# A change to a kernel

A Trainium2 kernel in Tile. Each change is traced through the code before it is run; then its result is given, and at the end why.

## The inputs

The reference program's inputs, by name, type and shape:

~~~text
L0_attn_x: float32 [1, 2048, 512]
L0_attn_Wq: float32 [2048, 512]
L0_attn_Wk: float32 [512, 512]
L0_attn_Wv: float32 [512, 512]
L0_attn_Wo: float32 [512, 2048]
L0_ffn_w_cls: float32 [64, 512]
L0_ffn_bias: float32 [64]
L0_ffn_w_gate_up: float32 [32, 512, 512]
L0_ffn_w_down: float32 [32, 256, 512]
~~~

## The kernel

This version passes the check below.

~~~python
from contextlib import ExitStack
import concourse.bass as bass
import concourse.tile as tile
from concourse import mybir
from concourse.bass import ts
from concourse.masks import make_identity
from concourse._compat import with_exitstack
F32 = mybir.dt.float32
I32 = mybir.dt.int32
BF16 = mybir.dt.bfloat16
AF = mybir.ActivationFunctionType
ALU = mybir.AluOpType
AX = mybir.AxisListType
PSUM = bass.MemoryType.PSUM
DRAM = bass.MemoryType.DRAM
P = 128
S = 2048
D = 512
H = 16
G = 4
R = H // G
HD = 128
SB = 512
NSB = S // SB
NC = SB // P
KD = D // P
E = 32
EZ = 64
TOPK = 8
CAP = 256
Q = 4
NQ = E // Q
SL = P // Q
C2 = SL + P
NCOL = NQ + 2 * E
FI = 256
NU = 10
AHEAD_W = 5
SCALE = 1.5
BIG = 16384.0
NONE = 4096
LISTED = S // P - 2
NS = P * NCOL
XW = D + E
XR = S + P
@with_exitstack
def linattn_moe(
    ctx: ExitStack,
    tc: tile.TileContext,
    x: bass.AP,
    wqT: bass.AP,
    wkT: bass.AP,
    wvT: bass.AP,
    woT: bass.AP,
    wcT: bass.AP,
    bias: bass.AP,
    wgu: bass.AP,
    wdn: bass.AP,
    cosT: bass.AP,
    sinT: bass.AP,
    out: bass.AP,
):
    nc = tc.nc
    dram = ctx.enter_context(tc.tile_pool(name="dram", bufs=1, space=DRAM))
    const = ctx.enter_context(tc.tile_pool(name="const", bufs=1))
    rows = dram.tile([XR, XW], F32, name="rows")
    acc = dram.tile([XR, D], F32, name="acc")
    slots = [dram.tile([NS, 1], I32, name=f"slots{k}") for k in range(TOPK)]
    recip = [[dram.tile([R, SL, P], F32, name=f"recip_{sb}_{g}") for g in range(G)] for sb in range(NSB)]
    ident = const.tile([P, P], F32, name="ident")
    make_identity(nc, ident)
    causal = const.tile([P, P], F32, name="causal")
    nc.gpsimd.memset(causal, 1.0)
    nc.gpsimd.affine_select(
        out=causal, in_=causal, compare_op=ALU.is_ge, fill=0.0, base=0,
        pattern=[[1, P]], channel_multiplier=-1,
    )
    before = const.tile([P, P], F32, name="before")
    nc.gpsimd.memset(before, 1.0)
    nc.gpsimd.affine_select(
        out=before, in_=before, compare_op=ALU.is_gt, fill=0.0, base=0,
        pattern=[[1, P]], channel_multiplier=-1,
    )
    ones = const.tile([P, P], F32, name="ones")
    nc.gpsimd.memset(ones, 1.0)
    pick = const.tile([P, NC, SL], F32, name="pick")
    nc.gpsimd.memset(pick, 0.0)
    for c in range(NC):
        nc.gpsimd.memset(pick[:, c, c : c + 1], 1.0)
    zend = const.tile([P, G], F32, name="zend")
    mhalf = const.tile([P, NC], F32, name="mhalf")
    nc.gpsimd.memset(mhalf, -0.5)
    off_e = const.tile([P, E], F32, name="off_e")
    nc.gpsimd.iota(off_e, pattern=[[-1, NQ], [-SL * NCOL, Q]], base=int(BIG), channel_multiplier=0,
                   allow_small_or_imprecise_dtypes=True)
    off_2 = const.tile([P, E], F32, name="off_2")
    nc.gpsimd.iota(off_2, pattern=[[1 - 2 * Q, NQ], [SL * NCOL - 2, Q]], base=SL * NCOL - NQ,
                   channel_multiplier=0, allow_small_or_imprecise_dtypes=True)
    places = const.tile([P, SL], F32, name="places")
    nc.gpsimd.iota(places, pattern=[[1, SL]], base=0, channel_multiplier=0,
                   allow_small_or_imprecise_dtypes=True)
    tok2 = const.tile([P, S // P, 2], BF16, name="tok2")
    nc.gpsimd.iota(tok2[:, :, 0], pattern=[[0, S // P]], base=0, channel_multiplier=1,
                   allow_small_or_imprecise_dtypes=True)
    nc.gpsimd.iota(tok2[:, :, 1], pattern=[[1, S // P]], base=-NONE // P, channel_multiplier=0,
                   allow_small_or_imprecise_dtypes=True)
    held = const.tile([P, NQ, 2], F32, name="held")
    nc.gpsimd.memset(held, 0.0)
    nobody_f = const.tile([P, NQ], F32, name="nobody_f")
    nc.gpsimd.iota(nobody_f, pattern=[[0, NQ]], base=S, channel_multiplier=1,
                   allow_small_or_imprecise_dtypes=True)
    bits = const.tile([P, E // 2], F32, name="bits")
    nc.gpsimd.memset(bits[:, 0:1], 1.0)
    for i in (1, 2, 4, 8):
        nc.gpsimd.tensor_scalar(bits[:, i : 2 * i], bits[:, :i], float(2 ** i), None, ALU.mult)
    mine = const.tile([P, Q], F32, name="mine")
    nc.gpsimd.memset(mine, 0.0)
    for j in range(Q):
        nc.gpsimd.memset(mine[ts(j, SL), j : j + 1], 1.0)
    tok = const.tile([P, S // P], I32, name="tok")
    nc.gpsimd.iota(tok, pattern=[[P, S // P]], base=0, channel_multiplier=1)
    nobody = const.tile([P, NCOL], I32, name="nobody")
    nc.gpsimd.iota(nobody, pattern=[[0, NCOL]], base=S, channel_multiplier=1)
    selcum = const.tile([P, E], F32, name="selcum")
    nc.gpsimd.memset(selcum, 0.0)
    bias_r = const.tile([P, EZ], F32, name="bias_r")
    wc = const.tile([P, KD, EZ], F32, name="wc")
    idx = const.tile([P, 2 * E], I32, name="idx")
    idx_8b = const.tile([P, TOPK, NQ], I32, name="idx_8b")
    idx_m_f = const.tile([P, NQ], F32, name="idx_m_f")
    ai_last = const.tile([P, TOPK], I32, name="ai_last")
    flags = const.tile([P, 4], I32, name="flags")
    slots_v = [t.rearrange("(p j) o -> p (j o)", p=P) for t in slots]
    units = ctx.enter_context(tc.tile_pool(name="units", bufs=NU))
    weights = {}
    more_units = []
    def load_pair(i):
        home = units if i % 5 < 3 else more_units[0]
        tag = "unit" if home is units else "more"
        for e in (2 * i, 2 * i + 1):
            gu = home.tile([P, KD, 2, FI // P, P], F32, tag=tag, name=f"gu_{e}")
            nc.sync.dma_start(out=gu.rearrange("p k a c f -> p k (a c f)"),
                              in_=wgu[e].rearrange("(k p) f -> p k f", p=P))
            weights[e] = gu
        dn = home.tile([P, 2, FI // P, D], F32, tag=tag, name=f"dn_{i}")
        for j in range(2):
            nc.sync.dma_start(out=dn[:, j], in_=wdn[2 * i + j].rearrange("(k p) f -> p k f", p=P))
            weights[2 * i + j] = weights[2 * i + j], dn[:, j]
    def list_further(ch, ai):
        for k in range(TOPK):
            nc.gpsimd.indirect_dma_start(
                out=slots[k][:, :],
                out_offset=bass.IndirectOffsetOnAxis(ap=ai[:, k : k + 1], axis=0),
                in_=tok[:, ch : ch + 1],
                in_offset=None,
                bounds_check=NS - 1,
                oob_is_err=False,
            )
    with ExitStack() as ph:
        wts = ph.enter_context(tc.tile_pool(name="wts", bufs=1))
        blk = ph.enter_context(tc.tile_pool(name="blk", bufs=2))
        xnp = ph.enter_context(tc.tile_pool(name="xnp", bufs=1))
        qkp = ph.enter_context(tc.tile_pool(name="qkp", bufs=2))
        zp = ph.enter_context(tc.tile_pool(name="zp", bufs=1))
        rdp = ph.enter_context(tc.tile_pool(name="rdp", bufs=NC))
        rowp = ph.enter_context(tc.tile_pool(name="rowp", bufs=NC))
        vap = ph.enter_context(tc.tile_pool(name="vap", bufs=NC))
        otp = ph.enter_context(tc.tile_pool(name="otp", bufs=G))
        stp = ph.enter_context(tc.tile_pool(name="stp", bufs=2))
        tmp = ph.enter_context(tc.tile_pool(name="tmp", bufs=2))
        sml = ph.enter_context(tc.tile_pool(name="sml", bufs=2))
        p_tr = ph.enter_context(tc.tile_pool(name="p_tr", bufs=2, space=PSUM))
        p_pj = ph.enter_context(tc.tile_pool(name="p_pj", bufs=2, space=PSUM))
        p_sc = ph.enter_context(tc.tile_pool(name="p_sc", bufs=1, space=PSUM))
        p_o = ph.enter_context(tc.tile_pool(name="p_o", bufs=2, space=PSUM))
        p_ms = ph.enter_context(tc.tile_pool(name="p_ms", bufs=1, space=PSUM))
        def load_row(ch, use):
            t = rowp.tile([P, D], F32, tag="row", name=f"x{use}_{ch}")
            nc.sync.dma_start(out=t, in_=x[ts(ch, P), :])
            return t
        def load_block(sb):
            xs = [load_row(sb * NC + c, "n") for c in range(NC)]
            if sb == 0:
                first_weights()
            cs = blk.tile([P, SB], F32, tag="cs", name=f"cs_{sb}")
            nc.sync.dma_start(out=cs, in_=cosT[:, ts(sb, SB)])
            sn = blk.tile([P, SB], F32, tag="sn", name=f"sn_{sb}")
            nc.sync.dma_start(out=sn, in_=sinT[:, ts(sb, SB)])
            return xs, cs, sn
        wk = units.tile([P, KD, G * HD], F32, tag="unit", name="wk")
        wv = units.tile([P, KD, G * HD], F32, tag="unit", name="wv")
        wq = [units.tile([P, KD, R * HD], F32, tag="unit", name=f"wq_{g}") for g in range(G)]
        wo = [units.tile([P, R, D], F32, tag="unit", name=f"wo_{g}") for g in range(G)]
        def first_weights():
            nc.sync.dma_start(out=wk, in_=wkT.rearrange("(k p) o -> p k o", p=P))
            nc.sync.dma_start(out=wq[0], in_=wqT[:, ts(0, R * HD)].rearrange("(k p) o -> p k o", p=P))
        blocks = {0: load_block(0)}
        nc.sync.dma_start(out=wv, in_=wvT.rearrange("(k p) o -> p k o", p=P))
        for g in range(1, G):
            nc.sync.dma_start(out=wq[g], in_=wqT[:, ts(g, R * HD)].rearrange("(k p) o -> p k o", p=P))
        for g in range(G):
            nc.sync.dma_start(out=wo[g], in_=woT[ts(g, R * HD), :].rearrange("(h p) o -> p h o", p=P))
        nc.sync.dma_start(out=wc, in_=wcT.rearrange("(k p) o -> p k o", p=P))
        nc.sync.dma_start(out=bias_r, in_=bias.to_broadcast([P, EZ]))
        def rstd_of(var, n, name):
            v = sml.tile([P, n], F32, tag=f"lnv{n}", name=f"lnv_{name}")
            nc.vector.tensor_scalar(v, var, 1e-5, None, ALU.add)
            r = sml.tile([P, n], F32, tag=f"lnr{n}", name=f"lnr_{name}")
            rstd_of.last = nc.gpsimd.tensor_tensor(r, v, mhalf[:, :n], ALU.pow)
            return r
        def norm_block(sb):
            xs, _, _ = blocks[sb]
            mv = sml.tile([P, NC, 2], F32, tag="mv4", name=f"mv_{sb}")
            for c in range(NC):
                st = sml.tile([P, 6], F32, tag="st", name=f"st_{sb}_{c}")
                nc.vector.bn_stats(st, xs[c])
                nc.vector.bn_aggr(mv[:, c, :], st)
            rstd = rstd_of(mv[:, :, 1], NC, f"{sb}")
            xT = xnp.tile([P, KD, SB], F32, tag="xT", name=f"xT_{sb}")
            for c in range(NC):
                xn = xs[c]
                nc.vector.tensor_scalar(
                    xn, xn, mv[:, c, 0:1], rstd[:, c : c + 1], ALU.subtract, ALU.mult
                )
                pt = p_tr.tile([P, KD, P], F32, tag="tr", name=f"pxt_{sb}_{c}")
                for k in range(KD):
                    nc.tensor.transpose(pt[:, k, :], xn[:, ts(k, P)], ident)
                nc.scalar.copy(xT[:, :, ts(c, P)], pt)
            return xT
        def values(sb, c, xT):
            pv = p_pj.tile([P, G, HD], F32, tag="pj", name=f"pv_{sb}_{c}")
            pvf = pv.rearrange("p g d -> p (g d)")
            for k in range(KD):
                nc.tensor.matmul(pvf, lhsT=xT[:, k, ts(c, P)], rhs=wv[:, k, :],
                                 start=(k == 0), stop=(k == KD - 1))
            va = vap.tile([P, G, HD], F32, tag="va", name=f"va_{sb}_{c}")
            nc.scalar.copy(va, pv)
            return va
        def rope_feature(dst, ps, sb, name):
            _, cs, sn = blocks[sb]
            b = tmp.tile([P, SB], F32, tag="rb", name=f"rb_{name}")
            hh = HD // 2
            nc.vector.tensor_tensor(dst, ps, cs, ALU.mult)
            nc.vector.tensor_tensor(b[:hh], ps[hh:], sn[hh:], ALU.mult)
            nc.vector.tensor_tensor(b[hh:], ps[:hh], sn[:hh], ALU.mult)
            nc.vector.tensor_tensor(dst, dst, b, ALU.add)
            nc.vector.tensor_scalar(b, dst, 0.0, None, ALU.min)
            nc.scalar.activation(b, b, AF.Exp)
            nc.vector.scalar_tensor_tensor(dst, dst, 0.0, b, ALU.max, ALU.add)
        def project(sb, g, xT):
            kT = qkp.tile([P, SB], F32, tag="kT", name=f"kT_{sb}_{g}")
            pk = p_pj.tile([P, SB], F32, tag="pj", name=f"pk_{sb}_{g}")
            for k in range(KD):
                nc.tensor.matmul(pk, lhsT=wk[:, k, ts(g, HD)], rhs=xT[:, k, :],
                                 start=(k == 0), stop=(k == KD - 1))
            rope_feature(kT, pk, sb, f"k{sb}_{g}")
            zT = zp.tile([P, SB], F32, tag="zT", name=f"zT_{sb}_{g}")
            nc.vector.tensor_tensor_scan(zT, ones[:, 0:1].to_broadcast([P, SB]), kT,
                                         zend[:, g : g + 1] if sb else 0.0, ALU.mult, ALU.add)
            if sb < NSB - 1:
                nc.scalar.copy(zend[:, g : g + 1], zT[:, SB - 1 :])
            qT = qkp.tile([P, R, SB], F32, tag="qT", name=f"qT_{sb}_{g}")
            for r in range(R):
                pq = p_pj.tile([P, SB], F32, tag="pj", name=f"pq_{sb}_{g}_{r}")
                for k in range(KD):
                    nc.tensor.matmul(pq, lhsT=wq[g][:, k, ts(r, HD)], rhs=xT[:, k, :],
                                     start=(k == 0), stop=(k == KD - 1))
                rope_feature(qT[:, r, :], pq, sb, f"q{sb}_{g}_{r}")
            pd = p_tr.tile([P, P], F32, tag="tr", name=f"pd_{sb}_{g}")
            for c in range(NC):
                cc = ts(c, P)
                qz = tmp.tile([P, R, P], F32, tag="qz", name=f"qz_{sb}_{g}_{c}")
                nc.vector.tensor_tensor(qz, qT[:, :, cc], zT[:, cc].unsqueeze(1).to_broadcast([P, R, P]),
                                        ALU.mult)
                for r in range(R):
                    nc.tensor.matmul(pd[ts(r, SL)], lhsT=pick[:, c, :], rhs=qz[:, r, :],
                                     start=(c == 0), stop=(c == NC - 1))
            rd = sml.tile([P, P], F32, tag="rd", name=f"rd_{sb}_{g}")
            nc.vector.tensor_scalar(rd, pd, 1e-6, None, ALU.add)
            nc.vector.reciprocal(rd, rd)
            nc.sync.dma_start(out=recip[sb][g].rearrange("r m t -> (r m) t"), in_=rd)
            rds = []
            for c in range(NC):
                t = rdp.tile([P, R, P], F32, tag="rds", name=f"rds_{sb}_{g}_{c}")
                nc.sync.dma_start(out=t, in_=recip[sb][g][:, c, :].unsqueeze(0).to_broadcast([P, R, P]))
                rds.append(t)
            return kT, qT, rds
        state = [None] * G
        def attend(sb, g, c, proj, va, oT):
            kT, qT, rds = proj
            n = f"{sb}_{g}_{c}"
            cc = ts(c, P)
            psc = p_sc.tile([P, R, P], F32, tag="sc", name=f"psc_{n}")
            nc.tensor.matmul(psc, lhsT=kT[:, cc], rhs=qT[:, :, cc], start=True, stop=True)
            at = tmp.tile([P, R, P], F32, tag="at", name=f"at_{n}")
            nc.vector.tensor_tensor(at, psc, causal.unsqueeze(1).to_broadcast([P, R, P]), ALU.mult)
            old = state[g]
            po = p_o.tile([P, R, P], F32, tag="o", name=f"po_{n}")
            if old is not None:
                nc.tensor.matmul(po, lhsT=old, rhs=qT[:, :, cc], start=True, stop=False)
            nc.tensor.matmul(po, lhsT=va[:, g, :], rhs=at, start=(old is None), stop=True)
            nc.vector.tensor_tensor(oT[:, :, cc], po, rds[c], ALU.mult)
            if sb < NSB - 1 or c < NC - 1:
                pk = p_tr.tile([P, HD], F32, tag="tr", name=f"pk_{n}")
                nc.tensor.transpose(pk, kT[:, cc], ident)
                kk = tmp.tile([P, HD], F32, tag="kk", name=f"kk_{n}")
                nc.scalar.copy(kk, pk)
                pst = p_ms.tile([P, HD], F32, tag="ms", name=f"pst_{n}")
                nc.tensor.matmul(pst, lhsT=kk, rhs=va[:, g, :], start=True, stop=True)
                new = stp.tile([P, HD], F32, tag=f"st{g}", name=f"state_{n}")
                if old is None:
                    nc.vector.tensor_copy(new, pst)
                else:
                    nc.vector.tensor_tensor(new, pst, old, ALU.add)
                state[g] = new
        def output(sb, c, oTs, between=None):
            ch = sb * NC + c
            x1 = load_row(ch, "1")
            px = p_pj.tile([P, D], F32, tag="pj", name=f"px_{ch}")
            for h in range(H):
                if between is not None and h == H // 2:
                    between()
                nc.tensor.matmul(px, lhsT=oTs[h // R][:, h % R, ts(c, P)], rhs=wo[h // R][:, h % R, :],
                                 start=(h == 0), stop=(h == H - 1))
            nc.vector.tensor_tensor(x1, px, x1, ALU.add)
            nc.scalar.dma_start(out=acc[ts(ch, P), :], in_=x1)
            st = sml.tile([P, 6], F32, tag="st", name=f"st2_{ch}")
            nc.vector.bn_stats(st, x1)
            mv = sml.tile([P, 2], F32, tag="mv", name=f"mv2_{ch}")
            nc.vector.bn_aggr(mv, st)
            rstd = rstd_of(mv[:, 1:2], 1, f"2_{ch}")
            xw = tmp.tile([P, XW], F32, tag="xw", name=f"xw_{ch}")
            nc.vector.tensor_scalar(xw[:, :D], x1, mv[:, 0:1], rstd, ALU.subtract, ALU.mult)
            return xw
        def route(ch, xw):
            pt = p_tr.tile([P, KD, P], F32, tag="tr", name=f"prt_{ch}")
            for k in range(KD):
                nc.tensor.transpose(pt[:, k, :], xw[:, ts(k, P)], ident)
            xrT = tmp.tile([P, KD, P], F32, tag="qz", name=f"xrT_{ch}")
            nc.scalar.copy(xrT, pt)
            pl = p_ms.tile([P, EZ], F32, tag="ms", name=f"pl_{ch}")
            for k in range(KD):
                nc.tensor.matmul(pl, lhsT=xrT[:, k, :], rhs=wc[:, k, :],
                                 start=(k == 0), stop=(k == KD - 1))
            nmx = sml.tile([P, 1], F32, tag="nmx", name=f"nmx_{ch}")
            nc.vector.tensor_reduce(nmx, pl, AX.X, ALU.max, negate=True)
            sc = sml.tile([P, EZ], F32, tag="scr", name=f"scr_{ch}")
            nc.scalar.activation(sc, pl, AF.Exp, bias=nmx)
            sm = sml.tile([P, 1], F32, tag="sm", name=f"sm_{ch}")
            nc.vector.tensor_reduce(sm, sc, AX.X, ALU.add)
            nc.vector.reciprocal(sm, sm)
            nc.vector.tensor_scalar(sc, sc, sm, None, ALU.mult)
            sb_ = sml.tile([P, EZ], F32, tag="sbias", name=f"sbias_{ch}")
            nc.vector.tensor_tensor(sb_, sc, bias_r, ALU.add)
            t8 = sml.tile([P, TOPK], F32, tag="t8", name=f"t8_{ch}")
            nc.vector.max(out=t8, in_=sb_)
            rest = sml.tile([P, EZ], F32, tag="rest", name=f"rest_{ch}")
            nc.vector.match_replace(out=rest, in_to_replace=t8, in_values=sb_, imm_value=-3.0e38)
            sel = sml.tile([P, EZ], F32, tag="sel", name=f"sel_{ch}")
            nc.vector.tensor_tensor(sel, sb_, rest, ALU.not_equal)
            nc.vector.tensor_tensor(sc, sc, sel, ALU.mult)
            ws = sml.tile([P, 1], F32, tag="ws", name=f"ws_{ch}")
            nc.vector.tensor_reduce(ws, sc, AX.X, ALU.add)
            nc.vector.tensor_scalar(ws, ws, 1e-20, None, ALU.add)
            nc.vector.reciprocal(ws, ws)
            nc.vector.tensor_scalar(sc, sc, ws, SCALE, ALU.mult, ALU.mult)
            wz = sml.tile([P, 1], F32, tag="wz", name=f"wz_{ch}")
            nc.vector.tensor_reduce(wz, sc[:, E:], AX.X, ALU.add)
            nc.vector.tensor_scalar(wz, wz, 1.0, None, ALU.add)
            nc.vector.tensor_scalar(xw[:, D:], sc[:, :E], wz, None, ALU.mult)
            nc.scalar.dma_start(out=rows[ts(ch, P), :], in_=xw)
            pp = p_ms.tile([P, E], F32, tag="ms", name=f"pp_{ch}")
            nc.tensor.matmul(pp, lhsT=before, rhs=sel[:, :E], start=True, stop=False)
            nc.tensor.matmul(pp, lhsT=ones, rhs=selcum, start=False, stop=True)
            nc.vector.tensor_tensor(selcum, selcum, sel[:, :E], ALU.add)
            pos = sml.tile([P, E], F32, tag="pos", name=f"pos_{ch}")
            nc.vector.tensor_copy(pos, pp)
            if ch >= LISTED:
                free = sml.tile([P, E], F32, tag="hi", name=f"free_{ch}")
                nc.vector.tensor_scalar(free, sel[:, :E], -float(NONE), float(NONE), ALU.mult, ALU.add)
                nc.vector.tensor_tensor(free, pos, free, ALU.add)
                here = tmp.tile([P, E, SL], BF16, tag="rb", name=f"here_{ch}")
                ph_ = p_ms.tile([P, NQ, 2], F32, tag="ms", name=f"ph_{ch}")
                for i in range(2):
                    es = slice(i * E // 2, (i + 1) * E // 2)
                    nc.vector.tensor_tensor(here[:, es],
                                            free[:, es].unsqueeze(2).to_broadcast([P, E // 2, SL]),
                                            places.unsqueeze(1).to_broadcast([P, E // 2, SL]), ALU.is_equal)
                    for q in range(i * NQ // 2, (i + 1) * NQ // 2):
                        nc.tensor.matmul(ph_[:, q, :],
                                         lhsT=here[:, Q * q : Q * (q + 1), :].rearrange("p e s -> p (e s)"),
                                         rhs=tok2[:, ch, :], start=True, stop=True)
                nc.vector.tensor_tensor(held, held, ph_, ALU.add)
            hi = sml.tile([P, E], F32, tag="hi", name=f"hi_{ch}")
            nc.vector.tensor_scalar(hi, pos, float(C2), float(P * NCOL - 1), ALU.is_ge, ALU.mult)
            mi = sml.tile([P, E], F32, tag="mi", name=f"mi_{ch}")
            nc.vector.scalar_tensor_tensor(mi, pos, float(SL), off_2, ALU.is_ge, ALU.mult)
            ad = sml.tile([P, E], F32, tag="ad", name=f"ad_{ch}")
            nc.vector.scalar_tensor_tensor(ad, pos, -float(NCOL), off_e, ALU.mult, ALU.add)
            nc.vector.tensor_tensor(hi, hi, mi, ALU.add)
            nc.vector.tensor_tensor(ad, ad, hi, ALU.add)
            ok = sml.tile([P, E], F32, tag="ok", name=f"ok_{ch}")
            nc.vector.scalar_tensor_tensor(ok, pos, float(CAP), sel[:, :E], ALU.is_lt, ALU.mult)
            nc.vector.tensor_tensor(ad, ad, ok, ALU.mult)
            a8 = sml.tile([P, TOPK], F32, tag="a8", name=f"a8_{ch}")
            nc.vector.max(out=a8, in_=ad)
            ai = ai_last
            if ch < S // P - 1:
                ai = sml.tile([P, TOPK], I32, tag="ai", name=f"ai_{ch}")
            nc.vector.tensor_scalar(ai, a8, -1.0, BIG, ALU.mult, ALU.add)
            return ch, ai
        def route_and_list(ch, xw):
            list_further(*route(ch, xw))
        xTs = {0: norm_block(0)}
        for t in slots_v:
            nc.gpsimd.dma_start(out=t, in_=nobody)
        zeros = tmp.tile([P, XW], F32, tag="xw", name="zeros")
        nc.gpsimd.memset(zeros, 0.0)
        nc.gpsimd.dma_start(out=rows[S:XR, :], in_=zeros)
        nc.gpsimd.dma_start(out=acc[S:XR, :], in_=zeros[:, :D])
        projs = {(0, 0): project(0, 0, xTs[0])}
        oTs = {}
        waiting = []
        for sb in range(NSB):
            last = sb == NSB - 1
            if not last:
                blocks[sb + 1] = load_block(sb + 1)
            for g in range(G):
                if g == 0:
                    vas = [values(sb, c, xTs[sb]) for c in range(NC)]
                if g + 1 < G:
                    projs[sb, g + 1] = project(sb, g + 1, xTs[sb])
                elif not last:
                    xTs[sb + 1] = norm_block(sb + 1)
                    projs[sb + 1, 0] = project(sb + 1, 0, xTs[sb + 1])
                if last and g == G - 1:
                    for i in range(2):
                        load_pair(i)
                oT = otp.tile([P, R, SB], F32, tag="oT", name=f"oT_{sb}_{g}")
                oTs[sb, g] = oT
                for c in range(NC):
                    attend(sb, g, c, projs[sb, g], vas[c], oT)
                    if g == G - 1:
                        if c != 1 and waiting:
                            route_and_list(*waiting.pop(0))
                        if c >= 1:
                            waiting.append((sb * NC + c - 1,
                                            output(sb, c - 1, [oTs[sb, i] for i in range(G)])))
            listed = []
            if last:
                for k in range(TOPK):
                    nc.sync.dma_start(out=idx_8b[:, k, :], in_=slots_v[k][:, :NQ])
                idx_m = sml.tile([P, NQ], I32, tag="idx_m", name="idx_m", bufs=1)
                nc.vector.tensor_reduce(idx_m, idx_8b.rearrange("p k c -> p c k"), AX.X, ALU.min)
                nc.vector.tensor_copy(idx_m_f, idx_m)
            xw = output(sb, NC - 1, [oTs[sb, i] for i in range(G)],
                        (lambda: listed.append(route(*waiting.pop(0)))) if last else None)
            with tc.issue_after(rstd_of.last.ins):
                for one in listed:
                    list_further(*one)
            while waiting:
                route_and_list(*waiting.pop(0))
            if last:
                route(sb * NC + NC - 1, xw)
            else:
                waiting.append((sb * NC + NC - 1, xw))
        pc = p_ms.tile([P, E], F32, tag="ms", name="pc")
        nc.tensor.matmul(pc, lhsT=ones, rhs=selcum, start=True, stop=True)
        big = sml.tile([P, 2, 2, E // 2], F32, tag="big", name="big")
        for i, n in enumerate((SL, C2)):
            nc.vector.tensor_scalar(big[:, i].rearrange("p a b -> p (a b)"), pc, float(n) + 0.5, None,
                                    ALU.is_ge)
        bigf = big.rearrange("p i a b -> p (i a) b")
        nc.vector.tensor_tensor(bigf, bigf, bits.unsqueeze(1).to_broadcast([P, 4, E // 2]), ALU.mult)
        bsum = sml.tile([P, 4], F32, tag="bsum", name="bsum")
        nc.vector.tensor_reduce(bsum, bigf, AX.X, ALU.add)
        nc.vector.tensor_copy(flags, bsum)
    more_units.append(ctx.enter_context(tc.tile_pool(name="more", bufs=6)))
    xgp = ctx.enter_context(tc.tile_pool(name="xgp", bufs=1))
    xep = ctx.enter_context(tc.tile_pool(name="xep", bufs=2))
    yp = ctx.enter_context(tc.tile_pool(name="yp", bufs=4))
    q_tr = ctx.enter_context(tc.tile_pool(name="q_tr", bufs=2, space=PSUM))
    q_gu = ctx.enter_context(tc.tile_pool(name="q_gu", bufs=2, space=PSUM))
    q_ta = ctx.enter_context(tc.tile_pool(name="q_ta", bufs=2, space=PSUM))
    q_y = ctx.enter_context(tc.tile_pool(name="q_y", bufs=2, space=PSUM))
    NF = FI // P
    M2 = CAP - C2
    EARLY = 3
    FIRST = 2
    AHEAD = Q
    idx8 = xgp.tile([P, TOPK, 2 * E], I32, name="idx8")
    idx_f = xgp.tile([P, NQ], F32, name="idx_f")
    idx_b = xgp.tile([P, NQ], I32, name="idx_b")
    idx_s = xgp.tile([P, NQ], I32, name="idx_s")
    same = xgp.tile([P, NQ, P], F32, name="same")
    _, words = nc.values_load_multi_w_load_instructions(
        flags[0:1, :], min_val=0, max_val=65535,
        skip_runtime_bounds_check_because="a sum of 16 different powers of two below 2^16",
    )
    def more(i, e):
        return (words[2 * i + e // 16] >> (e % 16)) & 1
    xg_b = [xgp.tile([P, XW], F32, name=f"xg_b{i}") for i in range(NQ)]
    xg_o = [xgp.tile([P, XW], F32, name=f"xg_o{i}") for i in range(AHEAD + 1)]
    xg_t = [xgp.tile([P, XW], F32, name=f"xg_t{i}") for i in range(AHEAD + 1)]
    for t in xg_o + xg_t:
        nc.scalar.mul(t, ident[:, 0:1].to_broadcast([P, XW]), 0.0)
    nc.vector.scalar_tensor_tensor(idx_f, held[:, :, 1], float(P), held[:, :, 0], ALU.mult, ALU.add)
    nc.vector.scalar_tensor_tensor(idx_f, idx_f, float(NONE), idx_m_f, ALU.add, ALU.min)
    nc.vector.tensor_copy(idx_b, idx_f)
    def find_same():
        dup = xep.tile([P, NQ], F32, tag="dup", name="dup")
        for i in range(NQ // Q):
            pr = q_tr.tile([P, Q, P], F32, tag="tr", name=f"pr_{i}")
            for j in range(Q):
                q = i * Q + j
                nc.tensor.matmul(pr[:, j, :], lhsT=idx_f[:, q : q + 1].to_broadcast([P, P]), rhs=ident,
                                 start=True, stop=True)
            qs = slice(i * Q, (i + 1) * Q)
            nc.vector.tensor_tensor(same[:, qs, :], pr, idx_f[:, qs].unsqueeze(2).to_broadcast([P, Q, P]),
                                    ALU.is_equal)
            later = yp.tile([P, Q, P], F32, tag="z", name=f"later_{i}", bufs=2)
            nc.vector.tensor_tensor(later, same[:, qs, :], before.unsqueeze(1).to_broadcast([P, Q, P]),
                                    ALU.mult)
            nc.vector.tensor_reduce(dup[:, qs], later, AX.X, ALU.max)
        row = xep.tile([P, NQ], F32, tag="row", name="row")
        nc.vector.tensor_tensor(row, nobody_f, idx_f, ALU.subtract)
        nc.vector.tensor_tensor(row, row, dup, ALU.mult)
        nc.vector.tensor_tensor(row, row, idx_f, ALU.add)
        nc.vector.tensor_copy(idx_s, row)
    def column(e, i):
        return idx[:, 2 * e + i : 2 * e + i + 1]
    def gather(t, i, n):
        return nc.gpsimd.indirect_dma_start(
            out=t,
            out_offset=None,
            in_=rows[:, :],
            in_offset=bass.IndirectOffsetOnAxis(ap=i, axis=0),
            bounds_check=n - 1,
            oob_is_err=False,
        )
    def gather_over(e):
        with tc.If(more(0, e)):
            gather(xg_o[e % (AHEAD + 1)], column(e, 0), S)
            gather(xg_t[e % (AHEAD + 1)], column(e, 1), S)
    def scatter(y, i):
        nc.gpsimd.indirect_dma_start(
            out=acc[:, :],
            out_offset=bass.IndirectOffsetOnAxis(ap=i, axis=0),
            in_=y,
            in_offset=None,
            bounds_check=XR - 1,
            compute_op=ALU.add,
        )
    def transposed(n, xg, xeT, m):
        pt = q_tr.tile([P, KD, P], F32, tag="tr", name=f"pe_{n}")
        for k in range(KD):
            nc.tensor.transpose(pt[:, k, :], xg[:, ts(k, P)], ident)
        nc.vector.tensor_copy(xeT, pt[:, :, :m])
    def group_up(q):
        xg = xg_b[q]
        xeT = xep.tile([P, KD, P], F32, tag="xeT_b", name=f"xeT_b{q}")
        transposed(f"b{q}", xg, xeT, P)
        wg = xep.tile([P, Q], F32, tag="wg", name=f"wg_{q}")
        nc.vector.tensor_tensor(wg, xg[:, D + Q * q : D + Q * (q + 1)], mine, ALU.mult)
        w = xep.tile([P, 1], F32, tag="w", name=f"w_{q}")
        nc.vector.tensor_reduce(w, wg, AX.X, ALU.add)
        acts = []
        for c in range(NF):
            pu = q_gu.tile([P, 2, P], F32, tag="gu", name=f"pu_b{q}_{c}")
            for k in range(KD):
                for j in range(Q):
                    nc.tensor.matmul(pu[ts(j, SL)], lhsT=xeT[:, k, ts(j, SL)],
                                     rhs=weights[Q * q + j][0][:, k, :, c, :],
                                     start=(k == 0), stop=(k == KD - 1))
            act = xep.tile([P, P], F32, tag=f"act_b{c}", name=f"act_b{q}_{c}")
            nc.scalar.activation(act, pu[:, 0, :], AF.Silu)
            nc.vector.scalar_tensor_tensor(act, act, w, pu[:, 1, :], ALU.mult, ALU.mult)
            acts.append(act)
        return acts
    def group_down(q, acts):
        py = q_y.tile([P, D], F32, tag="y", name=f"py_b{q}")
        for c, act in enumerate(acts):
            pa = q_ta.tile([P, P], F32, tag="ta", name=f"pa_{q}_{c}")
            nc.tensor.transpose(pa, act, ident)
            aT = xep.tile([P, P], F32, tag="aT_b", name=f"aT_b{q}_{c}")
            nc.scalar.copy(aT, pa)
            for j in range(Q):
                nc.tensor.matmul(py[ts(j, SL), :], lhsT=aT[:, ts(j, SL)], rhs=weights[Q * q + j][1][:, c, :],
                                 start=(c == 0), stop=(c == NF - 1))
        y = yp.tile([P, D], F32, tag="y", name=f"y_b{q}")
        nc.vector.tensor_copy(y, py)
        ps = q_y.tile([P, D], F32, tag="y", name=f"ps_{q}")
        nc.tensor.matmul(ps, lhsT=same[:, q, :], rhs=y, start=True, stop=True)
        z = yp.tile([P, D], F32, tag="z", name=f"z_{q}", bufs=2)
        if q < NQ - 1:
            nc.scalar.copy(z, ps)
            scatter(z, idx_s[:, q : q + 1])
        else:
            nc.vector.tensor_tensor(z, ps, so_far, ALU.add)
            last = nc.gpsimd.indirect_dma_start(
                out=out,
                out_offset=bass.IndirectOffsetOnAxis(ap=idx_s[:, q : q + 1], axis=0),
                in_=z,
                in_offset=None,
                bounds_check=S - 1,
                oob_is_err=False,
            )
            tc.add_manual_dep(last.ins, copied.ins.name,
                              mybir.DependencyInfo(mybir.DependencyClass.Sync, mybir.DependencyReason.DATA),
                              reason="rows of the output are written after the copy")
    def over(e, parts):
        n = f"{e}_{len(parts)}"
        m = sum(k for _, k in parts)
        xeT = xep.tile([P, KD, P + M2], F32, tag="xeT", name=f"xeT_{n}")
        at = 0
        for i, (xg, k) in enumerate(parts):
            transposed(f"{n}_{i}", xg, xeT[:, :, at : at + k], k)
            at += k
        aTs = []
        for c in range(NF):
            pu = q_gu.tile([P, 2, P + M2], F32, tag="gu", name=f"pu_{n}_{c}")
            for a in range(2):
                for k in range(KD):
                    nc.tensor.matmul(pu[:, a, :m], lhsT=weights[e][0][:, k, a, c, :], rhs=xeT[:, k, :m],
                                     start=(k == 0), stop=(k == KD - 1))
            aT = xep.tile([P, P + M2], F32, tag=f"aT{c}", name=f"aT_{n}_{c}")
            nc.scalar.activation(aT[:, :m], pu[:, 0, :m], AF.Silu)
            nc.vector.tensor_tensor(aT[:, :m], aT[:, :m], pu[:, 1, :m], ALU.mult)
            aTs.append(aT)
        at = 0
        pys = []
        for i, (xg, k) in enumerate(parts):
            pys.append(q_y.tile([P, D], F32, tag="y", name=f"py_{n}_{i}"))
        for c in range(NF):
            at = 0
            for py, (xg, k) in zip(pys, parts):
                nc.tensor.matmul(py[:k, :], lhsT=aTs[c][:, at : at + k], rhs=weights[e][1][:, c, :],
                                 start=(c == 0), stop=(c == NF - 1))
                at += k
        for i, (py, (xg, k)) in enumerate(zip(pys, parts)):
            y = yp.tile([P, D], F32, tag="y", name=f"y_{n}_{i}")
            if i:
                nc.vector.tensor_scalar(y[:k], py[:k], xg[:k, D + e : D + e + 1], None, ALU.mult)
            else:
                nc.scalar.mul(y[:k], py[:k], xg[:k, D + e : D + e + 1])
            scatter(y[:k], column(e, i)[:k])
    for i in range(2, AHEAD_W):
        load_pair(i)
    for q in range(EARLY):
        g = gather(xg_b[q], idx_b[:, q : q + 1], XR)
    with tc.issue_after(g.ins):
        list_further(S // P - 1, ai_last)
        for q in range(EARLY, NQ):
            gather(xg_b[q], idx_b[:, q : q + 1], XR)
    ahead = group_up(0)
    find_same()
    for q in range(FIRST):
        group_down(q, ahead)
        ahead = group_up(q + 1) if q + 1 < FIRST else None
    for k in range(TOPK):
        nc.scalar.dma_start(out=idx8[:, k, :], in_=slots_v[k][:, NQ:])
    nc.vector.tensor_reduce(idx, idx8.rearrange("p k c -> p c k"), AX.X, ALU.min)
    for e in range(AHEAD):
        gather_over(e)
    for q in range(NQ):
        if q < NQ - 1:
            for e in range(Q * q, E if q == NQ - 2 else Q * (q + 1)):
                if e + AHEAD < E:
                    gather_over(e + AHEAD)
                one = xg_o[e % (AHEAD + 1)], P
                two = xg_t[e % (AHEAD + 1)], M2
                with tc.If(more(0, e)):
                    with tc.If(more(1, e)) as cond:
                        over(e, [one, two])
                    with cond.Else():
                        over(e, [one])
        else:
            so_far = xg_o[0][:, :D]
            nc.gpsimd.indirect_dma_start(
                out=so_far,
                out_offset=None,
                in_=acc[:, :],
                in_offset=bass.IndirectOffsetOnAxis(ap=idx_b[:, q : q + 1], axis=0),
                bounds_check=XR - 1,
                oob_is_err=False,
            )
            copied = nc.sync.dma_start(out=out, in_=acc[:S, :])
        if ahead:
            group_down(q, ahead)
        for i in range(2 * q, 2 * q + 2):
            if i + AHEAD_W < E // 2:
                load_pair(i + AHEAD_W)
        if FIRST <= q + 1 < NQ:
            ahead = group_up(q + 1)
def _rope_tables():
    import numpy as np
    inv = np.float32(1.0) / np.power(
        np.float32(10000.0), np.arange(0, HD, 2, dtype=np.float32) / np.float32(HD)
    )
    freqs = np.outer(inv.astype(np.float32), np.arange(S, dtype=np.float32))
    cos, sin = np.cos(freqs), np.sin(freqs)
    return (
        np.ascontiguousarray(np.concatenate([cos, cos], 0), dtype=np.float32),
        np.ascontiguousarray(np.concatenate([sin, -sin], 0), dtype=np.float32),
    )
def kernel(**inputs):
    import numpy as np
    import concourse.bacc as bacc
    from concourse.bass_utils import run_bass_kernel_spmd
    given = {name: np.asarray(a) for name, a in inputs.items()}
    cosT, sinT = _rope_tables()
    arrays = {
        "x": given["L0_attn_x"].reshape(S, D),
        "wqT": given["L0_attn_Wq"].T,
        "wkT": given["L0_attn_Wk"].T,
        "wvT": given["L0_attn_Wv"].T,
        "woT": given["L0_attn_Wo"].T,
        "wcT": given["L0_ffn_w_cls"].T,
        "bias": given["L0_ffn_bias"].reshape(1, EZ),
        "wgu": given["L0_ffn_w_gate_up"],
        "wdn": given["L0_ffn_w_down"],
        "cosT": cosT,
        "sinT": sinT,
    }
    arrays = {f"in_{name}_dram": np.ascontiguousarray(a) for name, a in arrays.items()}
    nc = bacc.Bacc("TRN2", target_bir_lowering=False, num_devices=1)
    args = [
        nc.dram_tensor(name, a.shape, mybir.dt.from_np(a.dtype), kind="ExternalInput").ap()
        for name, a in arrays.items()
    ]
    args.append(nc.dram_tensor("out_0_dram", (S, D), F32, kind="ExternalOutput").ap())
    with tile.TileContext(nc) as tc:
        linattn_moe(tc, *args)
    r = run_bass_kernel_spmd(nc, [arrays], core_ids=[0])
    return r.results[0]["out_0_dram"].reshape(1, S, D)
~~~

## The check

Each version is built for the chip and then run in the instruction-level simulator with its race detector on. The run must end, and the outputs must be finite and agree with the reference within bounds. A version can fail by a data race, a semaphore race, a deadlock, NaN or inf, wrong values, a read of memory that it has not written, or a refusal by the build. The simulator fills memory that was never written with NaN and refuses most reads of bytes that still belong to an earlier tile. Tile gives a tile its slot at its first write; tiles of one tag take their slots in the order in which the code first writes them, while other ready work may be reordered; a deadlock over slots is found when the kernel is built.

## Change 1, to the kernel above

~~~diff
--- before.py
+++ after.py
@@ -19,6 +19,7 @@
 H = 16
 G = 4
 R = H // G
+T = 64
 HD = 128
 SB = 512
 NSB = S // SB
@@ -69,12 +70,7 @@
     recip = [[dram.tile([R, SL, P], F32, name=f"recip_{sb}_{g}") for g in range(G)] for sb in range(NSB)]
     ident = const.tile([P, P], F32, name="ident")
     make_identity(nc, ident)
-    causal = const.tile([P, P], F32, name="causal")
-    nc.gpsimd.memset(causal, 1.0)
-    nc.gpsimd.affine_select(
-        out=causal, in_=causal, compare_op=ALU.is_ge, fill=0.0, base=0,
-        pattern=[[1, P]], channel_multiplier=-1,
-    )
+    causal = const.tile([P, T], F32, name="causal")
     before = const.tile([P, P], F32, name="before")
     nc.gpsimd.memset(before, 1.0)
     nc.gpsimd.affine_select(
@@ -169,7 +165,8 @@
         stp = ph.enter_context(tc.tile_pool(name="stp", bufs=2))
         tmp = ph.enter_context(tc.tile_pool(name="tmp", bufs=2))
         sml = ph.enter_context(tc.tile_pool(name="sml", bufs=2))
-        p_tr = ph.enter_context(tc.tile_pool(name="p_tr", bufs=2, space=PSUM))
+        p_tr = ph.enter_context(tc.tile_pool(name="p_tr", bufs=1, space=PSUM))
+        p_st = ph.enter_context(tc.tile_pool(name="p_st", bufs=1, space=PSUM))
         p_pj = ph.enter_context(tc.tile_pool(name="p_pj", bufs=2, space=PSUM))
         p_sc = ph.enter_context(tc.tile_pool(name="p_sc", bufs=1, space=PSUM))
         p_o = ph.enter_context(tc.tile_pool(name="p_o", bufs=2, space=PSUM))
@@ -194,6 +191,14 @@
         def first_weights():
             nc.sync.dma_start(out=wk, in_=wkT.rearrange("(k p) o -> p k o", p=P))
             nc.sync.dma_start(out=wq[0], in_=wqT[:, ts(0, R * HD)].rearrange("(k p) o -> p k o", p=P))
+        upto = tmp.tile([P, P], F32, tag="kk", name="upto")
+        nc.gpsimd.memset(upto, 1.0)
+        nc.gpsimd.affine_select(
+            out=upto, in_=upto, compare_op=ALU.is_ge, fill=0.0, base=0,
+            pattern=[[1, P]], channel_multiplier=-1,
+        )
+        for a in range(P // T):
+            nc.gpsimd.tensor_copy(causal[ts(a, T)], upto[ts(a, T), ts(a, T)])
         blocks = {0: load_block(0)}
         nc.sync.dma_start(out=wv, in_=wvT.rearrange("(k p) o -> p k o", p=P))
         for g in range(1, G):
@@ -266,7 +271,7 @@
                     nc.tensor.matmul(pq, lhsT=wq[g][:, k, ts(r, HD)], rhs=xT[:, k, :],
                                      start=(k == 0), stop=(k == KD - 1))
                 rope_feature(qT[:, r, :], pq, sb, f"q{sb}_{g}_{r}")
-            pd = p_tr.tile([P, P], F32, tag="tr", name=f"pd_{sb}_{g}")
+            pd = p_ms.tile([P, P], F32, tag="ms", name=f"pd_{sb}_{g}")
             for c in range(NC):
                 cc = ts(c, P)
                 qz = tmp.tile([P, R, P], F32, tag="qz", name=f"qz_{sb}_{g}_{c}")
@@ -275,7 +280,7 @@
                 for r in range(R):
                     nc.tensor.matmul(pd[ts(r, SL)], lhsT=pick[:, c, :], rhs=qz[:, r, :],
                                      start=(c == 0), stop=(c == NC - 1))
-            rd = sml.tile([P, P], F32, tag="rd", name=f"rd_{sb}_{g}")
+            rd = sml.tile([P, P], F32, tag="rd", name=f"rd_{sb}_{g}", bufs=1)
             nc.vector.tensor_scalar(rd, pd, 1e-6, None, ALU.add)
             nc.vector.reciprocal(rd, rd)
             nc.sync.dma_start(out=recip[sb][g].rearrange("r m t -> (r m) t"), in_=rd)
@@ -290,29 +295,40 @@
             kT, qT, rds = proj
             n = f"{sb}_{g}_{c}"
             cc = ts(c, P)
-            psc = p_sc.tile([P, R, P], F32, tag="sc", name=f"psc_{n}")
-            nc.tensor.matmul(psc, lhsT=kT[:, cc], rhs=qT[:, :, cc], start=True, stop=True)
-            at = tmp.tile([P, R, P], F32, tag="at", name=f"at_{n}")
-            nc.vector.tensor_tensor(at, psc, causal.unsqueeze(1).to_broadcast([P, R, P]), ALU.mult)
+            halves = range(P // T)
+            half = [slice(c * P + a * T, c * P + (a + 1) * T) for a in halves]
+            psk = p_sc.tile([P, (R * T + HD)], F32, tag="sc", name=f"psk_{n}")
+            psc = psk[:, : R * T].rearrange("p (r t) -> p r t", r=R)
+            for a in halves:
+                nc.tensor.matmul(psc[ts(a, T)], lhsT=kT[:, half[a]], rhs=qT[:, :, half[a]],
+                                 start=True, stop=True)
+            nc.tensor.transpose(psk[:, R * T :], kT[:, cc], ident)
+            at = tmp.tile([P, R, T], F32, tag="at", name=f"at_{n}")
+            nc.vector.tensor_tensor(at, psc, causal.unsqueeze(1).to_broadcast([P, R, T]), ALU.mult)
+            kk = tmp.tile([P, HD], F32, tag="kk", name=f"kk_{n}")
+            nc.scalar.copy(kk, psk[:, R * T :])
+            po = p_o.tile([P, P // T, R, T], F32, tag="o", name=f"po_{n}")
             old = state[g]
-            po = p_o.tile([P, R, P], F32, tag="o", name=f"po_{n}")
             if old is not None:
-                nc.tensor.matmul(po, lhsT=old, rhs=qT[:, :, cc], start=True, stop=False)
-            nc.tensor.matmul(po, lhsT=va[:, g, :], rhs=at, start=(old is None), stop=True)
-            nc.vector.tensor_tensor(oT[:, :, cc], po, rds[c], ALU.mult)
-            if sb < NSB - 1 or c < NC - 1:
-                pk = p_tr.tile([P, HD], F32, tag="tr", name=f"pk_{n}")
-                nc.tensor.transpose(pk, kT[:, cc], ident)
-                kk = tmp.tile([P, HD], F32, tag="kk", name=f"kk_{n}")
-                nc.scalar.copy(kk, pk)
-                pst = p_ms.tile([P, HD], F32, tag="ms", name=f"pst_{n}")
-                nc.tensor.matmul(pst, lhsT=kk, rhs=va[:, g, :], start=True, stop=True)
-                new = stp.tile([P, HD], F32, tag=f"st{g}", name=f"state_{n}")
-                if old is None:
-                    nc.vector.tensor_copy(new, pst)
-                else:
-                    nc.vector.tensor_tensor(new, pst, old, ALU.add)
-                state[g] = new
+                nc.tensor.matmul(po[:, 0], lhsT=old[:, 1], rhs=qT[:, :, half[0]], start=True, stop=False)
+            n_new = 2 if sb < NSB - 1 or c < NC - 1 else 1
+            pst = p_st.tile([P, 2, HD], F32, tag="pst", name=f"pst_{n}")
+            for a in range(n_new):
+                to = slice(0, (a + 1) * T)
+                nc.tensor.matmul(pst[:, a], lhsT=kk[to], rhs=va[to, g, :], start=True, stop=True)
+            new = stp.tile([P, 2, HD], F32, tag=f"st{g}", name=f"state_{n}")
+            if old is None:
+                nc.vector.tensor_copy(new, pst)
+            else:
+                nc.vector.tensor_tensor(new[:, :n_new], pst[:, :n_new],
+                                        old[:, 1:].to_broadcast([P, n_new, HD]), ALU.add)
+            state[g] = new
+            nc.tensor.matmul(po[:, 1], lhsT=new[:, 0], rhs=qT[:, :, half[1]], start=(old is None), stop=False)
+            for a in halves:
+                nc.tensor.matmul(po[:, a], lhsT=va[ts(a, T), g, :], rhs=at[ts(a, T)],
+                                 start=False, stop=(a == 1))
+            nc.vector.tensor_tensor(oT[:, :, cc].rearrange("p r (a t) -> p a r t", a=P // T), po,
+                                    rds[c].rearrange("p r (a t) -> p a r t", a=P // T), ALU.mult)
         def output(sb, c, oTs, between=None):
             ch = sb * NC + c
             x1 = load_row(ch, "1")
~~~

### Trace

1. The diff, in order.
- `T = 64` is added.
- `causal` shrinks to `[P, T]` and loses its memset and select.
- `p_tr` goes to `bufs=1`; new PSUM pool `p_st`, `bufs=1`.
- New tile `upto` (tag `kk`) holds the triangle; two GpSimd copies fill `causal`.
- `pd` moves from `p_tr` to `p_ms`, tag `ms`.
- `rd` gets `bufs=1`.
- `attend`: `psk` holds two half-scores and the key transpose; `at` is `[P,R,T]`; `po` is `[P,2,R,T]`; `pst` and `new` are `[P,2,HD]`; `po` receives three or four matmuls.

2. PSUM banks. `p_tr` 1, `p_st` 1, `p_pj` 2, `p_sc` 1, `p_o` 2, `p_ms` 1: 8 banks. Tile sizes per partition: `psk` (256+128)×4 = 1536 B, `po` 2×4×64×4 = 2048 B, `pst` 1024 B, `pd` 512 B. Each fits one bank.

3. SBUF. `stp`: 4 tags × 2 bufs × 512 B more = +4096 B. `at`: 2 × 1024 B less = −2048. `causal` −256. `rd` −512. Net +1280 B per partition. The base total is not formed here; the growth is small.

4. `causal`. `upto[p, j]` is 1 for j ≥ p. `causal[0:64]` takes `upto[0:64, 0:64]` and `causal[64:128]` takes `upto[64:128, 64:128]`, so both halves hold the 64-wide triangle. All 128 partitions are written before the first `attend`. Source and destination use the same partitions, and all operands are SBUF, legal for GpSimd. `upto` is first in tag `kk` and its last reader is the second copy, so its slot returns before `kk_0_0_1` needs it.

5. Slots. Can the single `ms` slot deadlock? Code order for sb = 0: `pd_0_0`, `pd_0_1`, attends of g = 0, `pd_0_2`, and so on. `pd` is released by `tensor_scalar(rd, pd, 1e-6, ...)`, which needs the single `rd` slot. The previous `rd` is released by its DMA to `recip[sb][g]`, a fresh DRAM tile, so `rd` frees without waiting on `attend`. The `rds` loads wait on `rdp` slots but read DRAM, holding neither `rd` nor `pd`. Route's `pl`, `pp`, `ph_` are each consumed before the next `ms` tile is written. With one `tr` slot, `pxt` and `prt` are each released by their own `nc.scalar.copy`. `stp` holds `old` and `new`, two slots per tag. No cycle appears.

6. `psk`. a = 0 writes partitions 0–63, columns 0–255; a = 1 writes partitions 64–127, the same columns. Both have `start=True, stop=True`. The fp32 transpose writes columns 256–383 on all partitions. Nothing accumulates into this bank afterwards, so clearing bits leaves the data readable. VectorE (`at`) and ScalarE (`kk`) read one tile, which Tile orders. Every byte read was written.

7. `pst` and `new`. `pst[:, 0]` = keys 0–63 ᵀ values, `pst[:, 1]` = keys 0–127 ᵀ values, each `start=True`. The second clears bits only; column block 0 keeps its data. Both contract from partition 0. `new[:, 0]` is the state after the first half, `new[:, 1]` after the chunk. At sb = 3, c = 3, `n_new` is 1 and only `[:, :1]` is read; `state[g]` is not read later. The full copy `tensor_copy(new, pst)` occurs only with `old is None`, where `n_new` is 2.

8. `po` written-bits, first trip (`old is None`). The Trainium skill, PSUM — Partial Sum Buffer, states that a first matmul clears the bits over the whole bank on the quadrants written, and a later one overwrites where a bit is clear and adds where set. `matmul(po[:, 1], lhsT=new[:, 0], ..., start=True)` clears all 512 columns on 128 partitions and sets 256–511. a = 0 overwrites columns 0–255; a = 1 adds into 256–511. Correct: the first half has no earlier state.

9. `po`, middle and last trips. `matmul(po[:, 0], lhsT=old[:, 1], start=True)` clears the bank and sets 0–255. `po[:, 1]` with `start=False` finds clear bits and overwrites. a = 0 and a = 1 add. This matches the idiom of one first flag per bank with disjoint columns. The final multiply maps token a×64+t alike in `oT` and `rds`. The arithmetic holds.

10. `po`, neighbours on TensorE. The loop `for a in halves` issues back to back `matmul(po[:, 0], lhsT=va[0:64, g, :], rhs=at[0:64])` and `matmul(po[:, 1], lhsT=va[64:128, g, :], rhs=at[64:128])`. The Trainium skill, TensorE: Matmul & The Clock Gate, states that the row position comes from the operands' start partition and that matmuls in distinct row groups run concurrently, starting about 4 ns apart. These two sit on rows 0–63 and rows 64–127. Both write partitions 0–127 of the same 2048 B tile, hence one bank and all four quadrants, 256 columns each. Is anything placed between them? Both read the same `at` and `va` and write the same `po`; no instruction, manual edge or other engine lies between. Tile gives two TensorE instructions queue order only, which does not cover different row tiles in one bank. The PSUM page records that two writes from different row tiles of one tiling mode into one bank and quadrant raise the collision error at four or more columns, and disjoint columns do not help. This occurs on the first call, `attend(0, 0, 0)`, and on all 64 calls.

11. Other TensorE pairs, same question. The `psc` pair contracts over all 128 rows and differs in output partitions: column tiles, on disjoint quadrants, allowed. The `pst` pair both start at row 0 (64 rows, then 128), so their rows overlap. `pd[ts(r, SL)]` keeps its column tiling in a bank of its own. Only the pair in step 10 splits rows.

12. Removed blocks. The `pk` tile and its copy are replaced by `psk[:, R*T:]` with the same producer and consumer; Tile regenerates the waits. The guard `sb < NSB - 1 or c < NC - 1` survives as `n_new`.

13. Weighing. Space, slots, initial writes and values close in steps 2–9. The fault left is the pair of row-tiled writes into the single bank of `po`, present on every schedule since the two are adjacent in program order on one tile. The forecast is a PSUM bank conflict reported as a data race in the first `attend`. A refusal at build time for the same pair or for SBUF space is the lesser possibility, as is the pair going unreported.

Verdict before the run: it fails with a data race (chance of passing: 22 in 100).

### Result

The version failed with a data race.

~~~text
PsumBankConflict: PSUM bank conflict (core 0): PE WRITE(po_0_0_0_561) and the earlier PE WRITE(po_0_0_0_561) both use PSUM bank 5, partitions 0-31, and nothing orders them: the earlier instruction is PE instruction #104 and engine PE is only synchronized with PE instructions through #101. PSUM collision: two Tensor Engine matmuls from different row tiles (stationary operands at SBUF partitions 0 and 64, tiling mode 64x128) write the same PSUM bank quadrant (partitions 0-127 and 0-127) without ordering. The PE array runs different row tiles of one tiling mode concurrently; on trn2 this is NRT error 1004 (PSUM_COLLISION) at 4 or more fp32 columns per matmul and silently wrong sums at 1-2 columns.
Prior Instruction I-568 :  PE Matmult out=[dt.float32@po_0_0_0_561_set:[[512, 128], [1, 256]]] in=[dt.float32@at_0_0_0_557_set:[[256, 64], [1, 256]], dt.float32@va_0_0_422_set:[[512, 64], [1, 128]]] start_tensor_calc=False stop_tensor_calc=False tile_size=(64, 128) tile_position=(0, 0) 
Current Instruction I-569 :  PE Matmult out=[dt.float32@po_0_0_0_561_set+256:[[512, 128], [1, 256]]] in=[dt.float32@at_0_0_0_557_set+16384:[[256, 64], [1, 256]], dt.float32@va_0_0_422_set+32768:[[512, 64], [1, 128]]] start_tensor_calc=False stop_tensor_calc=True tile_size=(64, 128) tile_position=(64, 0)  update:S[PE_49]++1
~~~

## Trying a fix

Step 10 found this fault: PE #104 (I-568, row tile 0) and I-569 (row tile 64), in 64x128 mode, both write `po_0_0_0_561` in bank 5. Each row tile needs its own bank; `p_o` already has two, so the eight-bank total stands.

~~~diff
--- before.py
+++ after.py
@@ -308,8 +308,8 @@
             kk = tmp.tile([P, HD], F32, tag="kk", name=f"kk_{n}")
             nc.scalar.copy(kk, psk[:, R * T :])
-            po = p_o.tile([P, P // T, R, T], F32, tag="o", name=f"po_{n}")
+            po = [p_o.tile([P, R, T], F32, tag="o", name=f"po_{n}_{a}") for a in halves]
             old = state[g]
             if old is not None:
-                nc.tensor.matmul(po[:, 0], lhsT=old[:, 1], rhs=qT[:, :, half[0]], start=True, stop=False)
+                nc.tensor.matmul(po[0], lhsT=old[:, 1], rhs=qT[:, :, half[0]], start=True, stop=False)
             n_new = 2 if sb < NSB - 1 or c < NC - 1 else 1
             pst = p_st.tile([P, 2, HD], F32, tag="pst", name=f"pst_{n}")
@@ -324,10 +324,10 @@
                                         old[:, 1:].to_broadcast([P, n_new, HD]), ALU.add)
             state[g] = new
-            nc.tensor.matmul(po[:, 1], lhsT=new[:, 0], rhs=qT[:, :, half[1]], start=(old is None), stop=False)
+            nc.tensor.matmul(po[1], lhsT=new[:, 0], rhs=qT[:, :, half[1]], start=True, stop=False)
             for a in halves:
-                nc.tensor.matmul(po[:, a], lhsT=va[ts(a, T), g, :], rhs=at[ts(a, T)],
-                                 start=False, stop=(a == 1))
-            nc.vector.tensor_tensor(oT[:, :, cc].rearrange("p r (a t) -> p a r t", a=P // T), po,
-                                    rds[c].rearrange("p r (a t) -> p a r t", a=P // T), ALU.mult)
+                nc.tensor.matmul(po[a], lhsT=va[ts(a, T), g, :], rhs=at[ts(a, T)],
+                                 start=(a == 0 and old is None), stop=True)
+            for a in halves:
+                nc.vector.tensor_tensor(oT[:, :, half[a]], po[a], rds[c][:, :, ts(a, T)], ALU.mult)
         def output(sb, c, oTs, between=None):
             ch = sb * NC + c
~~~

The two row tiles now write separate live tiles, hence separate banks, and each bank's reuse waits for its multiply on VectorE. Each bank opens with its own `start=True`: `po[1]` at the state product, `po[0]` at the old state or, on the first chunk, at the value product. The eight banks are unchanged. Each call now takes both `o` slots, but both multiplies precede the next call, so no cycle is seen. A fault past the first call remains the smaller risk. Chance of passing: 87 in 100.

The patched version passed the check.

The pass confirms that a separate tile, hence a bank, for each half removes the conflict in the simulator; the patched version was not run on a chip. The patch cures the fault and keeps the half-chunk scheme. It gives up the second `po` buffer: one call fills both `o` slots, so the next call's `po` writes wait for the multiplies. One tag per half with `bufs=1` would take the same two banks.

## Why change 1 failed

The deciding rule is from the Trainium skill, PSUM — Partial Sum Buffer: matmuls from different row tiles of one tiling mode may not write one bank and quadrant at the same time, and queue order does not keep them apart. In the original kernel, `lhsT=va[:, g, :]` contracted over all 128 rows, so `po` saw no split into row tiles.

A chip would likely be harmed too (not run): that page records error 1004 at four or more fp32 columns per matmul, and these write 256.

The trace in hindsight. Step 10 decided it, and the result bears it out.

Step 3 left the SBUF total unformed; the version built and ran, which settles space, the slot question of step 5 and the build refusal raised in step 13, as well as the doubt that the pair would go unreported. The first run stopped in the first `attend`; the patched version ran to the end within bounds, which supports the values of step 7. The flags of steps 8 and 9 were not tested as traced, since the patch gives each half its own bank and its own start. Step 11 closed the `psc` and `pst` pairs; the patched version drew no report on them in any call, which agrees in the simulator only. No second fault showed.

To carry over. When matmuls run as different row tiles of one tiling mode, because their operands start at different SBUF partitions, as when a contraction is split, check whether they write one PSUM bank and quadrant with nothing but queue order between them. Disjoint columns of one bank do not separate them; a separate live PSUM tile for each row tile does.
